# A change to a kernel

A Trainium2 kernel in raw Bass. Each change is traced through the code before it is run; then its result is given, and at the end why.

## The inputs

From the reference program:

~~~python
kernel_name = 'mk_perceiver_d2_seqx_r2_c9a521'
~~~

The reference program's inputs, by name, type and shape:

~~~text
x: float32 [8, 64, 512]
ctx_1024: float32 [8, 512, 512]
mask_BxS2_ik0: int32 [8, 512]
L0_xattn_ln_gamma: float32 [512]
L0_xattn_ln_beta: float32 [512]
L0_xattn_w_q: float32 [512, 1024]
L0_xattn_w_kv: float32 [512, 2048]
L0_xattn_w_out: float32 [1024, 512]
L0_xattn_b_out: float32 [512]
L0_xattn_gate: float32 [1]
L0_attn_Wq: float32 [512, 512]
L0_attn_Wk: float32 [512, 512]
L0_attn_Wv: float32 [512, 512]
L0_attn_Wo: float32 [512, 512]
L0_attn_W_gamma: float32 [16]
L0_attn_b_gamma: float32 [16]
L0_attn_W_lambda: float32 [16]
L0_attn_b_lambda: float32 [16]
L0_ffn_positions: int32 [512]
L0_ffn_theta: float32 [32]
L0_ffn_gamma1: float32 [512]
L0_ffn_gamma2: float32 [512]
L0_ffn_q_w: float32 [512, 1024]
L0_ffn_q_b: float32 [1024]
L0_ffn_k_w: float32 [512, 1024]
L0_ffn_k_b: float32 [1024]
L0_ffn_v_w: float32 [512, 1024]
L0_ffn_v_b: float32 [1024]
L0_ffn_o_w: float32 [1024, 512]
L0_ffn_o_b: float32 [512]
L0_ffn_router_w: float32 [512, 31]
L0_ffn_router_b: float32 [31]
L0_ffn_sh_w1: float32 [512, 512]
L0_ffn_sh_b1: float32 [512]
L0_ffn_sh_w2: float32 [512, 512]
L0_ffn_sh_b2: float32 [512]
L0_ffn_re_w1: float32 [31, 512, 512]
L0_ffn_re_b1: float32 [31, 512]
L0_ffn_re_w2: float32 [31, 512, 512]
L0_ffn_re_b2: float32 [31, 512]
L1_xattn_Wq: float32 [512, 512]
L1_xattn_bq: float32 [512]
L1_xattn_Wk: float32 [512, 512]
L1_xattn_bk: float32 [512]
L1_xattn_Wv: float32 [512, 512]
L1_xattn_bv: float32 [512]
L1_xattn_Wo: float32 [512, 512]
L1_xattn_bo: float32 [512]
L1_attn_Wq: float32 [512, 512]
L1_attn_Wk: float32 [512, 512]
L1_attn_Wv: float32 [512, 512]
L1_attn_Wo: float32 [512, 512]
L1_attn_Wig: float32 [512, 4]
L1_attn_big: float32 [4]
L1_attn_Wfg: float32 [512, 4]
L1_attn_bfg: float32 [4]
L1_attn_norm_w: float32 [4, 128]
L1_attn_Wdown: float32 [512, 512]
L1_ffn_gate_w: float32 [512, 16]
L1_ffn_gate_b: float32 [16]
L1_ffn_w1: float32 [16, 512, 704]
L1_ffn_b1: float32 [16, 704]
L1_ffn_w3: float32 [16, 512, 704]
L1_ffn_b3: float32 [16, 704]
L1_ffn_w2: float32 [16, 704, 512]
L1_ffn_b2: float32 [16, 512]
L1_ffn_sw1: float32 [512, 1408]
L1_ffn_sb1: float32 [1408]
L1_ffn_sw3: float32 [512, 1408]
L1_ffn_sb3: float32 [1408]
L1_ffn_sw2: float32 [1408, 512]
L1_ffn_sb2: float32 [512]
~~~

## The kernel

This version passes the check below. Parts that the changes do not touch are left out, as marked.

~~~python
from contextlib import ExitStack
import concourse.bass as bass
from concourse import mybir
import numpy as np
P = 128
F32 = mybir.dt.float32
F32R = mybir.dt.float32r
I32 = mybir.dt.int32
U32 = mybir.dt.uint32
ALU = mybir.AluOpType
ACT = mybir.ActivationFunctionType
AX_X = mybir.AxisListType.X
NSEQ, SEQ, DIM, CTX = 8, 64, 512, 512
TOK = NSEQ * SEQ
NT = TOK // P
KT = DIM // P
# ... lines 17 to 47 left out
        self.queue, self.emit, self.after = queue, emit, after
# ... lines 49 to 89 left out
            elif s.awaited:
                ins.then_inc(self.sem, 1)
            at += 1
        return at
    def _skip(self, eng, begin, end, seen):
        before, skipped = self.steps[begin].reached, self.steps[end].reached - self.steps[begin].reached
        if skipped:
            if before:
                eng.wait_ge(self.sem, before)
            eng.sem_inc(self.sem, skipped)
        streams = {}
        for s in self.steps[begin:end]:
            if isinstance(s, Transfer) and s.stand_in is None and not s.local:
                streams.setdefault(id(s.stream), []).append(s)
            elif isinstance(s, Transfer) and s.stand_in and self.steps[begin].inner:
                self._wait(eng, s.after, seen)
                s.stand_in(eng).then_inc(s.stream.sem, 16)
        for ts in streams.values():
            if ts[0].count > 16:
                eng.wait_ge(ts[0].stream.sem, ts[0].count - 16)
            eng.sem_inc(ts[0].stream.sem, 16 * len(ts))
class BeginIf(Step):
    inner = False
class EndIf(Step):
    pass
class Stream:
    def __init__(self, sem):
        self.sem, self.total = sem, 0
class Transfer(Step):
    def __init__(self, issuer, stream, emit, after):
        Step.__init__(self, stream, emit, after)
        stream.total += 16
        self.stream, self.count = stream, stream.total
        self.stand_in = None
        self.local = False
def transfer(issuer, stream, emit, *after):
    t = Transfer(issuer, stream, emit, [s for s in after if s is not None])
    for s in t.after:
        s.awaited = True
    issuer.steps.append(t)
    return t
class Ring:
    def __init__(self, buffers):
        self.buffers, self.read, self.n = buffers, [None] * len(buffers), 0
        self.closed = ()
    def take(self, i=None):
        if i is None:
            while self.n % len(self.buffers) in self.closed:
                self.n += 1
            i = self.n % len(self.buffers)
            self.n += 1
# ... lines 141 to 146 stand in the diff
        return ctx.enter_context(nc.sbuf_tensor(name, shape, dt))
    x = sbuf("x_tok", [P, NT, DIM])
    xn = sbuf("xn_tok", [P, NT, DIM])
    xnT = sbuf("xnT", [P, KT, TOK])
    cols = sbuf("cols", [P, NCOLS])
    rows = sbuf("rows", [P, NROWS])
    ident = sbuf("ident", [P, P])
    mask_ij = sbuf("mask_ij", [P, P])
    mask_ji = sbuf("mask_ji", [P, P])
    upto = sbuf("upto", [P, P])
    small = sbuf("small", [P, 1024])
    NW = 8
    SPLIT_SLOT = 4
    SPLIT_ARENA = (8 - (NW - SPLIT_SLOT)) * SLOT
    with nc.sbuf_tensor("below_split", [P, SPLIT_SLOT * SLOT], F32):
        with nc.sbuf_tensor("split", [P, 8, KT, DIM], F32R) as split:
            pass
    wmem = sbuf("weights", [P, NW * SLOT])
    wslots = [wmem[:, i * SLOT:(i + 1) * SLOT] for i in range(NW)]
    ARENA = 23424
    EXPERTS_END = ARENA - 4 * DIM - 3 * KT * CTX
    arena = sbuf("arena", [P, ARENA])
    banks = [ctx.enter_context(nc.psum_tensor(f"bank{i}", [P, 512], F32)) for i in range(8)]
    def sem(name):
        return ctx.enter_context(nc.semaphore(name))
    pe, dve, act, pool, sp = (Queue(sem("s_" + n)) for n in ("tensor", "vector", "scalar", "gpsimd", "sync"))
    compute = (pe, dve, act, pool)
    def col(name, j=0, n=1, lo=0, hi=P):
        a = COLS[name][0] + j
        return cols[lo:hi, a:a + n]
    def row(name, j=0, n=None):
        a, w = ROWS[name]
        return rows[:, a + j:a + j + (w if n is None else n)]
    def over_last(ap, n):
        return ap.unsqueeze(2).to_broadcast([ap.shape[0], ap.shape[1], n])
    def over_middle(ap, n):
        return ap.unsqueeze(1).to_broadcast([ap.shape[0], n, ap.shape[1]])
    class Layout:
        def __init__(self, first=0):
            self.at = first
        def __call__(self, *shape):
            n = 1
            for d in shape:
                n *= d
            assert self.at + n <= ARENA, (self.at, n)
            v = arena[:, self.at:self.at + n]
            self.at += n
            if len(shape) == 2:
                v = v.rearrange("p (a b) -> p a b", a=shape[0])
            if len(shape) == 3:
                v = v.rearrange("p (a b c) -> p a b c", a=shape[0], b=shape[1])
            return v
    def stage_end():
        last = [next(s for s in reversed(q.steps) if not isinstance(s, (BeginIf, EndIf))) for q in compute]
        fence.clear()
        fence.extend(last)
        for q in compute:
            q(lambda e: e.nop(), *last)
# ... lines 205 to 232 left out
    wring = Ring(wslots)
    class Weight:
        def __init__(self, name, chunk, slot=None):
            self.i, buf, read = wring.take(slot)
            assert read != "held", name
            self.view = buf.rearrange("p (k n) -> p k n", k=KT)
            src = A[name][chunk]
            self.landed = transfer(sp, wstreams[self.i], lambda e: e.dma_start(buf, src), read)
# ... lines 241 to 329 left out
    class FeatureMajor:
        def __init__(self, src, dst, ring, affine=False):
            self.src, self.dst, self.ring, self.affine = src, dst, ring, affine
            self.banks = [ring.take() for _ in range(KT)]
        def tile(self, i, written):
            for k, (_, bank, free) in enumerate(self.banks):
# ... lines 336 to 338 left out
        def finish(self):
            dst, done = self.dst, []
            for k, (bi, bank, _) in enumerate(self.banks):
# ... lines 342 to 350 left out
                done.append(c)
            return done
    def to_feature_major(src, dst, ring, written, affine=False):
# ... lines 354 to 370 left out
    def multiply_and_normalise(srcT, nk, weights, finish, norm, src, *after):
        written, normed = [], []
        f = FeatureMajor(src, xnT, Ring(banks[4:8]))
        for i, step in multiply(srcT, nk, weights, Ring(banks[0:3]), finish, *after):
# ... lines 375 to 382 left out
    def cross_attention(layer, head_dim, scale, load_weights, q_affine, masked, meanwhile=None):
# ... lines 384 to 386 left out
        L = Layout(SPLIT_ARENA)
        qT = L(tiles, TOK)
        kT1, v1 = L(KT, CTX), L(CTX // P, DIM)
        qblk = [L(P) for _ in range(2)]
        if layer == 1:
            assert L.at <= EXPERTS_END
            L = Layout(EXPERTS_END)
# ... lines 394 to 399 left out
        banks_p, banks_s = Ring(banks[0:3]), Ring(banks[3:5])
        banks_t, banks_o = Ring(banks[5:6]), Ring(banks[6:8])
# ... lines 402 to 416 left out
        def split_weights(part, name, w):
            for k in range(KT):
                a = split_tile(split_k if name == "k" else split_v, w.view, k, w.landed,
                               kv_read.get(part * NSEQ - 1), *entered)
            w.release(a)
            weights_split[name, part] = a
# ... lines 423 to 440 left out
        def kv_groups(c):
            done, part = [], c // NSEQ
            ctx2 = split_ctx[c % 2]
            def key_group(m):
                bi, bank, free = banks_p.take()
                s = multiply_split(bank, lambda a, k: split_k[a][:, k, m * P:(m + 1) * P],
                                   lambda b, k: ctx2[b][:, k, :], free, ctx_split[c], weights_split["k", part])
# ... lines 448 to 453 left out
                done.append(o)
                kv_read[c] = s
            def value_group(t):
                bi, bank, free = banks_p.take()
                s = multiply_split(bank, lambda a, k: ctx2[a][:, k, t * P:(t + 1) * P],
                                   lambda b, k: split_v[b][:, k, :], free, ctx_split[c], weights_split["v", part])
# ... lines 460 to 465 left out
                done.append(o)
                kv_read[c] = s
            kv_ready[c] = done
# ... lines 469 to 471 left out
        def plain_groups(ring):
            done = kv_ready[0] = []
            w_k, w_v = first_weights
            def key_group(m):
# ... lines 476 to 478 left out
                done.append(act(lambda e: e.activation(kT[0][:, m, :], bank[:, :], ACT.Identity, bias=col("bk", m)),
                                s, load_cols))
                ring.free(bi, done[-1])
            def value_group(t):
# ... lines 483 to 485 left out
                done.append(act(lambda e: e.copy(v[0][:, t, :], bank[:, :]), s))
                ring.free(bi, done[-1])
# ... lines 488 to 508 left out
        def attend(w_q, xnT_ready):
            zero = [pool(lambda e, z=z: e.memset(z, 0.0)) for z in qblk]
            q_done, s = [], None
            for m in range(tiles):
                bi, bank, free = banks_p.take()
                w = w_q[m // 4]
                s = project_into(bank[:, :], w, (m % 4) * P, P, lambda k: xnT[:, k, :], free, *xnT_ready)
                if q_affine:
                    c = act(lambda e, m=m, bank=bank: e.activation(qT[:, m, :], bank[:, :], ACT.Identity,
                                                                   bias=col("bq", m)), s, load_cols)
                else:
                    c = act(lambda e, m=m, bank=bank: e.copy(qT[:, m, :], bank[:, :]), s)
# ... lines 521 to 531 left out
            blk_ring, score_ring, prob_ring, probT_ring = Ring(qblk), Ring(scores), Ring(prob), Ring(probT)
            def unit_scores(c, u):
# ... lines 534 to 537 left out
                a = pool(lambda e: e.tensor_copy(blk[r0:r1, 0:SEQ], qT[r0:r1, tile, b * SEQ:(b + 1) * SEQ]),
                         q_done[tile], free, zero[ji])
                a = pool(lambda e: e.tensor_copy(blk[r1:r1 + head_dim, SEQ:P],
                                                 qT[r1:r1 + head_dim, tile, b * SEQ:(b + 1) * SEQ]),
# ... lines 542 to 582 left out
            def unit_values(c, u):
# ... lines 584 to 593 left out
                for h in range(2):
                    lo = r0 + h * head_dim
                    hi = lo + head_dim
                    dst = qT[lo:hi, tile, b * SEQ:(b + 1) * SEQ]
                    src = bank[lo:hi, h * SEQ:(h + 1) * SEQ]
                    if q_affine:
                        o = dve(lambda e, dst=dst, src=src, lo=lo, hi=hi: e.tensor_scalar(
                            dst, src, col("bv", m, 1, lo, hi), None, ALU.add), s, load_cols)
# ... lines 602 to 639 left out
            return qT, last_o
# ... lines 641 to 651 left out
    def self_attention_inputs(weights, feature_major, token_major, ring, xnT_ready):
        done = {}
        for n, dst in feature_major.items():
            w = weights[n]
            for m in range(KT):
                bi, bank, free = ring.take()
                s = project_into(bank[:, :], w, m * P, P, lambda k: xnT[:, k, :], free, *xnT_ready)
                c = act(lambda e, m=m, bank=bank, dst=dst: e.copy(dst[:, m, :], bank[:, :]), s)
                ring.free(bi, c)
                done[n] = c
            w.release(s)
        for n, dst in token_major.items():
            w = weights[n]
            for i in range(NT):
                bi, bank, free = ring.take()
                s = project_tokens(bank[:, :], lambda k, i=i: xnT[:, k, i * P:(i + 1) * P], w, 0, DIM, free,
                                   *xnT_ready)
                c = dve(lambda e, i=i, bank=bank, dst=dst: e.tensor_copy(dst[:, i, :], bank[:, :]), s)
                ring.free(bi, c)
                done[n] = c
            w.release(s)
        return done
# ... lines 674 to 679 left out
    class Experts:
        def __init__(self, layer, n, chosen, hidden_tiles, last_rows, L):
# ... lines 682 to 699 left out
            self.gather_ring = Ring(list(range(4)))
# ... lines 701 to 828 left out
        def run(self, weights, activate, L, first_weights, then=None, meanwhile=None):
# ... lines 830 to 837 left out
            ring_t, ring_up, ring_down = Ring(banks[0:2]), Ring(banks[2:6]), Ring(banks[6:8])
            gather_ring, out_ring, long_ring = self.gather_ring, Ring(list(range(3))), Ring(list(range(3)))
            tok_ring, hid_ring = Ring(self.tokT), Ring(self.hid)
            stage_end()
# ... lines 842 to 853 left out
            def transpose_rows(got, dst, free, gather_ring=gather_ring):
                gi, src, landed = got
                bi, bank, bfree = ring_t.take()
# ... lines 857 to 861 left out
                ring_t.free(bi, c)
                return c
            def up(ex, w_up, tokT, tok_ready, hid, hid_free, width):
                per_bank = 512 // width
                done = []
                for m0 in range(0, ht, per_bank):
# ... lines 868 to 876 left out
                    for m in ms:
                        o, r = (m - m0) * width, self.rows_of[m]
                        done.append(activate(hid[0:r, m, :], m, r, width, [b[0:r, o:o + width] for _, b, _ in got],
                                             [s for _, _, s in got], ex, hid_free))
                    for bi, _, _ in got:
                        ring_up.free(bi, done[-1])
                for w in w_up:
                    w.release(s)
                return done, s
# ... lines 886 to 911 left out
            for ex in range(self.n):
                w_up, w2 = first_weights[ex] if ex < len(first_weights) else weights(ex)
                hi, hid, hfree = hid_ring.take()
                done, s = up(ex, w_up, tokT, tok_ready, hid, hfree, P)
# ... lines 916 to 925 left out
                pend = (ex, 0, hid, 0, done, w2, hi)
# ... lines 927 to 948 left out
            def stored():
                return [t for t in out_ring.read if t is not None]
            first_stored = stored()
            with only_if(self.over[0:1, self.n:self.n + 1], self.over_ready):
# ... lines 953 to 957 left out
                for ex in range(self.n):
                    with only_if(self.over[0:1, ex:ex + 1], inner=True):
# ... lines 960 to 965 left out
                        done, _ = up(ex, w_up, self.tokT_long, tok_ready, self.hid_long, free, 3 * P)
                        for c in range(1, CHUNKS):
                            s = down(ex, c, self.hid_long, (c - 1) * P, done, w2, zeroed)
# ... lines 969 to 971 left out
            if meanwhile:
                meanwhile([next(s for s in reversed(q.steps) if not isinstance(s, (BeginIf, EndIf, Transfer)))
                           for q in (pe, act, dve)], first_stored + stored())
            combine(expert_out[layer], self.first_at, self.first_gate, gather_ring, self.gather_streams,
                        self.gather, then, *first_stored)
            return added
    def layer0_cross_attention():
        small_reset()
        def key_value_weights(part):
            return Weight("L0_xattn_w_kv", part), Weight("L0_xattn_w_kv", 2 + part)
        a = []
        def normalise():
            a.extend(transfer(sp, Stream(sem(f"s_x{i}")), lambda e, i=i: e.dma_start(x[:, i, :], A["x"][:, i, :]))
                     for i in range(NT))
            for slot, src in enumerate((x, xn)):
                scaled = [layer_statistics(i, src, slot, a[i]) for i in range(NT)]
                a[:] = [layer_scale(i, src, xn, slot, scaled[i]) for i in range(NT)]
        attend = cross_attention(0, 64, 64 ** -0.5, key_value_weights, False, False, normalise)
        w_q = [Weight("L0_xattn_w_q", c) for c in range(2)]
        load_late()
        xnT_ready = to_feature_major(xn, xnT, Ring(banks[4:8]), a, affine=True)
        oT, o_ready = attend(w_q, xnT_ready)
        w_out = [Weight("L0_xattn_w_out", c) for c in range(2)]
        tanh_gate = small_buf("tanh_gate", 1)
        tg = act(lambda e: e.activation(tanh_gate[:, :], row("gate"), ACT.Tanh), load_rows[0])
        def finish_gated(i, bank, s):
            a = dve(lambda e: e.tensor_tensor(xn[:, i, :], bank[:, :], row("b_out"), ALU.add), s, load_rows[0])
            return dve(lambda e: e.scalar_tensor_tensor(out=x[:, i, :], in0=xn[:, i, :], scalar=tanh_gate[:, 0:1],
                                                        in1=x[:, i, :], op0=ALU.mult, op1=ALU.add), a, tg)
        ready = multiply_and_normalise(oT, 8, w_out, finish_gated, lambda i, a: layer_norm(i, x, xn, 0, a), xn,
                                       o_ready)
        stage_end()
        return ready
    def layer0_linear_attention(ready):
        x_ready, xn_ready, xnT_ready = ready
        small_reset()
        W = {n: Weight("L0_attn_" + n, 0) for n in ("Wk", "Wq", "Wv", "Wo")}
        ring = Ring(banks)
        L = Layout()
        qT, vT, k_tok, yT = L(KT, TOK), L(KT, TOK), L(NT, DIM), L(KT, TOK)
        ksq = L(NT, DIM)
        done = self_attention_inputs(W, {}, {"Wk": k_tok}, ring, xnT_ready)
        G = NT * HEADS
        g = {n: small_buf("g_" + n, G) for n in ("n2", "rn", "sum", "kbar", "zg", "zl", "log", "one_rho", "L", "minus_L", "tmp")}
        def by_head(buf):
            return buf[:, :, :].rearrange("p i (h d) -> p (i h) d", h=HEADS)
        a = pool(lambda e: e.tensor_tensor(ksq[:, :, :], k_tok[:, :, :], k_tok[:, :, :], ALU.mult), done["Wk"])
        a = dve(lambda e: e.tensor_reduce(g["n2"][:, :], by_head(ksq), AX_X, ALU.add), a)
        a = act(lambda e: e.activation(g["rn"][:, :], g["n2"][:, :], ACT.Sqrt), a)
        a = dve(lambda e: e.tensor_scalar(g["rn"][:, :], g["rn"][:, :], 1e-12, None, ALU.max), a)
# ... lines 1022 to 1028 stand in the diff
            a = dve(lambda e: e.tensor_tensor(d3, s3, over_middle(row(w), NT), ALU.mult), a, load_rows[0])
            return dve(lambda e: e.scalar_tensor_tensor(out=d3, in0=d3, scalar=1.0 / 32, in1=over_middle(row(b), NT),
                                                        op0=ALU.mult, op1=ALU.add), a)
        b = gate_logit(g["zg"], "W_gamma", "b_gamma", a)
        a = gate_logit(g["zl"], "W_lambda", "b_lambda", a)
        a = act(lambda e: e.activation(g["zl"][:, :], g["zl"][:, :], ACT.Exp), a)
        b = act(lambda e: e.activation(g["zg"][:, :], g["zg"][:, :], ACT.Exp, scale=-1.0), b)
        a = dve(lambda e: e.tensor_scalar(g["zl"][:, :], g["zl"][:, :], 1.0, None, ALU.add), a)
        b = dve(lambda e: e.tensor_scalar(g["zg"][:, :], g["zg"][:, :], 1.0, None, ALU.add), b)
        a = dve(lambda e: e.tensor_tensor(g["tmp"][:, :], g["zl"][:, :], g["zg"][:, :], ALU.mult), a, b)
# ... lines 1039 to 1044 stand in the diff
        minus_ready = dve(lambda e, bank=bank: e.tensor_copy(g["minus_L"][:, :], bank[:, 0:G]), s)
        L_ready = dve(lambda e: e.tensor_scalar(g["L"][:, :], g["minus_L"][:, :], -1.0, None, ALU.mult), minus_ready)
# ... lines 1047 to 1053 stand in the diff
            for hm in range(KT):
                h = 4 * hm + j
                s = pe(lambda e, hm=hm, h=h: e.matmul(ybank[r:r + 32, hm * P:(hm + 1) * P],
                                                      k_tok[:, i, 32 * h:32 * h + 32], dec[:, hm, :],
                                                      start=True, stop=True), ready, k_ready, yfree)
            decay_ring.free(di, s)
            y_ready = act(lambda e: e.copy(yT[r:r + 32, :, i * P:(i + 1) * P],
                                           ybank[r:r + 32, :].rearrange("p (a b) -> p a b", a=KT)), s)
            ring_y.free(yi, y_ready)
            return y_ready
        def decayed(i, r, j, di, dec, ex, s2, ai, abank):
            a = dve(lambda e: e.tensor_tensor(dec, abank[:, :].rearrange("p (a b) -> p a b", a=KT), dec, ALU.mult),
                    ex, s2)
            ring_a.free(ai, a)
            return lambda: lambda: values(i, r, j, di, dec, a)
        def scores(i, j):
            r = 32 * j
            li, lbank, lfree = ring_l.take()
            for hm in range(KT):
                c = i * HEADS + 4 * hm + j
                s = broadcast_rows(lbank[:, hm * P:(hm + 1) * P], g["L"][:, c:c + 1], L_ready, lfree)
            ai, abank, afree = ring_a.take()
            for hm in range(KT):
                s2 = pe(lambda e, hm=hm: e.matmul(
                    abank[:, hm * P:(hm + 1) * P], vT[r:r + 32, hm, i * P:(i + 1) * P],
                    qT[r:r + 32, hm, i * P:(i + 1) * P], start=True, stop=True),
                        afree, done["Wq"], done["Wv"])
            di, dec, dfree = decay_ring.take()
            for hm in range(KT):
                c = i * HEADS + 4 * hm + j
                a = dve(lambda e, hm=hm, c=c: e.scalar_tensor_tensor(
                    out=dec[:, hm, :], in0=lbank[:, hm * P:(hm + 1) * P], scalar=g["minus_L"][:, c:c + 1],
                    in1=mask_ji[:, :], op0=ALU.add, op1=ALU.add), s, dfree, masks_ready, minus_ready)
            ring_l.free(li, a)
            ex = act(lambda e: e.activation(dec, dec, ACT.Exp), a)
            return lambda: decayed(i, r, j, di, dec, ex, s2, ai, abank)
        y_ready = pipeline([lambda i=i, j=j: scores(i, j) for i in range(NT) for j in range(4)])
        ready = multiply_and_normalise(yT, 4, [W["Wo"]], finish_plain, lambda i, a: rms_norm(
            i, xn, xn, row("gamma1"), layer_norm(i, x, xn, 0, a)), xn, y_ready)
        stage_end()
        return ready
    def layer0_self_attention(ready):
        x_ready, xn_ready, xnT_ready = ready
        small_reset()
        W = {n: Weight("L0_ffn_" + n, 0) for n in ("q1", "q2", "k1", "k2")}
        W_v = [Weight("L0_ffn_v", c) for c in range(2)]
        W_o = [Weight("L0_ffn_o", c) for c in range(2)]
        L = Layout()
        attn_out = xn
        q1, q2, k1, k2 = (L(KT, TOK) for _ in range(4))
        v_tok = L(NT, 2 * DIM)
        cos, sin, ang = L(SEQ), L(SEQ), L(SEQ)
        rope_ring = Ring([[L(DIM) for _ in range(4)]])
        soft_ring = Ring([L(KT, P) for _ in range(3)])
        probT_ring = Ring([L(KT, P) for _ in range(2)])
# ... lines 1109 to 1121 left out
            a = dve(lambda e: e.tensor_scalar(turns, turns, ROUND, None, ALU.add), a)
            a = dve(lambda e: e.tensor_scalar(turns, turns, -ROUND, None, ALU.add), a)
            src = ang
            for c in (C1, C2, C3):
                a = dve(lambda e, c=c, src=src: e.scalar_tensor_tensor(out=dst, in0=turns, scalar=-c, in1=src,
                                                                       op0=ALU.mult, op1=ALU.add), a)
                src = dst
            if shift:
                a = dve(lambda e: e.tensor_scalar(dst, dst, shift, None, ALU.add), a)
            a = dve(lambda e: e.tensor_scalar(dst, dst, PI, -PI, ALU.min, ALU.max), a)
            return act(lambda e: e.activation(dst, dst, ACT.Sin), a), a
        sin_ready, a = sine(sin, 0.0, ang_done)
        cos_ready, a = sine(cos, PI / 2, a)
        ring = Ring(banks)
        rope_cos, rope_sin = over_middle(cos, NSEQ), over_middle(sin, NSEQ)
        def by_seq(ap):
            return ap.rearrange("p (b s) -> p b s", b=NSEQ)
        for wa, wb, o1, o2, ba, bb in (("q1", "q2", q1, q2, "q_b1", "q_b2"), ("k1", "k2", k1, k2, "k_b1", "k_b2")):
            for m in range(KT):
                ai, abank, free = ring.take()
                s1 = project_into(abank[:, :], W[wa], m * P, P, lambda k: xnT[:, k, :], free, *xnT_ready)
                bi, bbank, free = ring.take()
                s2 = project_into(bbank[:, :], W[wb], m * P, P, lambda k: xnT[:, k, :], free, *xnT_ready)
                W[wa].release(s1)
                W[wb].release(s2)
                ri, (ta, tb, tc, td), rfree = rope_ring.take()
                e1 = act(lambda e, m=m, abank=abank, ta=ta, ba=ba: e.activation(ta, abank[:, :], ACT.Identity,
                                                                                bias=col(ba, m)), s1, rfree, load_cols)
                e2 = act(lambda e, m=m, bbank=bbank, tb=tb, bb=bb: e.activation(tb, bbank[:, :], ACT.Identity,
                                                                                bias=col(bb, m)), s2)
                ring.free(ai, e1)
                ring.free(bi, e2)
                c1 = dve(lambda e, m=m, o1=o1, ta=ta: e.tensor_tensor(by_seq(o1[:, m, :]), by_seq(ta), rope_cos,
                                                                      ALU.mult), e1, cos_ready)
                c2 = pool(lambda e, tb=tb, tc=tc: e.tensor_tensor(by_seq(tc), by_seq(tb), rope_sin, ALU.mult), e2,
                          sin_ready, rfree)
                c3 = dve(lambda e, m=m, o2=o2, ta=ta: e.tensor_tensor(by_seq(o2[:, m, :]), by_seq(ta), rope_sin,
                                                                      ALU.mult), e1, sin_ready)
                c4 = pool(lambda e, tb=tb, td=td: e.tensor_tensor(by_seq(td), by_seq(tb), rope_cos, ALU.mult), e2,
                          cos_ready)
                c5 = dve(lambda e, m=m, o1=o1, tc=tc: e.tensor_tensor(o1[:, m, :], o1[:, m, :], tc, ALU.subtract), c1,
                         c2)
                qk_ready = dve(lambda e, m=m, o2=o2, td=td: e.tensor_tensor(o2[:, m, :], o2[:, m, :], td, ALU.add), c3,
                               c4)
                rope_ring.free(ri, qk_ready)
        for i in range(NT):
            for n in range(2):
                bi, bank, free = ring.take()
                s = project_tokens(bank[:, :], lambda k, i=i: xnT[:, k, i * P:(i + 1) * P], W_v[n], 0, DIM, free,
                                   *xnT_ready)
# ... lines 1172 to 1181 stand in the diff
            si, sbank, sfree = ring_s.take()
            for hm in range(KT):
                for half, (qq, kk) in enumerate(((q1, k1), (q2, k2))):
                    s = pe(lambda e, hm=hm, qq=qq, kk=kk, half=half: e.matmul(
                        sbank[:, hm * P:(hm + 1) * P], qq[r:r + 32, hm, i * P:(i + 1) * P],
                        kk[r:r + 32, hm, i * P:(i + 1) * P], start=(half == 0), stop=(half == 1)),
                           sfree, qk_ready)
            pi, pr, pfree = soft_ring.take()
            s3 = sbank[:, :].rearrange("p (a b) -> p a b", a=KT)
            a = dve(lambda e: e.tensor_tensor(pr, s3, mask_q, ALU.add), s, pfree)
            ring_s.free(si, a)
            a = dve(lambda e: e.tensor_reduce(mx[:, u, :], pr, AX_X, ALU.max), a)
            a = dve(lambda e: e.tensor_scalar(mx[:, u, :], mx[:, u, :], -(64 ** -0.5), None, ALU.mult), a)
            for hm in range(KT):
                ex = act(lambda e, hm=hm: e.activation(pr[:, hm, :], pr[:, hm, :], ACT.Exp, bias=mx[:, u, hm:hm + 1],
                                                       scale=64 ** -0.5, accum_out=sm[:, u, hm:hm + 1]), a)
            return lambda: normalised(i, j, u, pi, pr, ex)
        def normalised(i, j, u, pi, pr, ex):
            a = dve(lambda e: e.reciprocal(sm[:, u, :], sm[:, u, :]), ex)
            a = pool(lambda e: e.tensor_tensor(pr, pr, over_last(sm[:, u, :], P), ALU.mult), a)
            return lambda: transposed(i, j, pi, pr, a)
        def transposed(i, j, pi, pr, a):
            ti, tbank, tfree = ring_t.take()
            for hm in range(KT):
                s = pe(lambda e, hm=hm: e.transpose(tbank[:, hm * P:(hm + 1) * P], pr[:, hm, :], ident[:, :]), a,
                       tfree)
            soft_ring.free(pi, s)
            qi, pt, qfree = probT_ring.take()
            c = act(lambda e: e.copy(pt, tbank[:, :].rearrange("p (a b) -> p a b", a=KT)), s, qfree)
            ring_t.free(ti, c)
            return lambda: attended(i, j, qi, pt, c)
        def attended(i, j, qi, pt, c):
            oi, obank, ofree = ring_o.take()
            r = (j % 2) * 64
            for hm in range(KT):
                h = 4 * hm + j
                s = pe(lambda e, hm=hm, h=h: e.matmul(obank[r:r + 64, hm * P:(hm + 1) * P],
                                                      v_tok[:, i, 64 * h:64 * h + 64], pt[:, hm, :],
                                                      start=True, stop=True), c, ofree, v_ready)
            probT_ring.free(qi, s)
            o3 = oT[r:r + 64, j // 2::2, i * P:(i + 1) * P]
            vb = cols[r:r + 64, COLS["v_b"][0] + j // 2:COLS["v_b"][0] + 8:2]
            o = dve(lambda e: e.tensor_tensor(o3, obank[r:r + 64, :].rearrange("p (a b) -> p a b", a=KT),
                                              over_last(vb, P), ALU.add), s)
            ring_o.free(oi, o)
            return o
        o_ready = pipeline([lambda n=n: scores(n, n // 4, n % 4) for n in range(NT * 4)])
        def finish_attention(i, bank, s):
            a = dve(lambda e: e.tensor_tensor(attn_out[:, i, :], bank[:, :], xn[:, i, :], ALU.add), s)
            return dve(lambda e: e.tensor_tensor(attn_out[:, i, :], attn_out[:, i, :], row("o_b"), ALU.add), a)
# ... lines 1232 to 1234 left out
        stage_end()
        return ready
    def layer0_experts(ready):
# ... lines 1238 to 1247 left out
        def key_value_weights(part):
            return Weight("L1_xattn_Wk", part, KV_SLOTS[0]), Weight("L1_xattn_Wv", part, KV_SLOTS[1])
        plain_groups, enter, attend = cross_attention(1, 32, 32 ** -0.5, key_value_weights, True, True)
        L = Layout()
        attn_out, an, anT = xn, L(NT, DIM), xnT
        ring = Ring(banks)
        for i in range(NT):
# ... lines 1255 to 1257 left out
            x_ready = pool(lambda e, i=i: e.tensor_tensor(x[:, i, :], x[:, i, :], row("sh_b2"), ALU.add), a)
        experts = Experts(0, E0, TOP0, HT0, P, L)
        gates_ready = experts.route(router_w, row("router_b"), anT, anT_ready, Ring(banks[7:8]))
# ... lines 1261 to 1263 left out
        up_ring, down_ring = Ring(banks[0:4]), Ring(banks[4:8])
# ... lines 1265 to 1291 left out
        f = FeatureMajor(xn, xnT, Ring(banks[4:8]))
        X = {}
        groups = []
        def second_context(steps, stores):
            groups.extend(enter(steps, stores))
            X["Wq"] = Weight("L1_xattn_Wq", 0)
# ... lines 1298 to 1307 left out
        xnT_ready = f.finish()
        stage_end()
        return X, attend, xnT_ready
    def layer1_cross_attention(ready):
        X, attend, xnT_ready = ready
        small_reset()
        oT, o_ready = attend([X["Wq"]], xnT_ready)
        X["Wo"] = Weight("L1_xattn_Wo", 0)
        def finish_bias(i, bank, s):
            a = dve(lambda e: e.tensor_tensor(xn[:, i, :], bank[:, :], row("bo"), ALU.add), s)
            return dve(lambda e: e.tensor_tensor(x[:, i, :], xn[:, i, :], x[:, i, :], ALU.add), a)
        ready = multiply_and_normalise(oT, 4, [X["Wo"]], finish_bias, lambda i, a: layer_norm(i, x, xn, 0, a), xn,
                                       o_ready)
        stage_end()
        return ready
    def layer1_lstm(ready):
        x_ready, xn_ready, xnT_ready = ready
        small_reset()
        W = {n: Weight("L1_attn_" + n, 0) for n in ("Wq", "Wk", "Wv", "Wo", "Wifg", "Wdown")}
        L = Layout()
        qT, kT, v_tok, o_tok, h_tok = L(4, TOK), L(4, TOK), L(NT, DIM), L(NT, DIM), L(NT, DIM)
        ring = Ring(banks)
        NH, CAP = 4, 15.0
        ifg = small_buf("ifg", NT, 8)
        bi, bank, free = ring.take()
        for i in range(NT):
            s = project_tokens(bank[:, i * 8:(i + 1) * 8], lambda k, i=i: xnT[:, k, i * P:(i + 1) * P], W["Wifg"], 0, 8,
                               free, *xnT_ready)
        W["Wifg"].release(s)
        b3 = bank[:, 0:8 * NT].rearrange("p (i x) -> p i x", i=NT)
        a = dve(lambda e: e.tensor_tensor(ifg, b3, over_middle(row("b_ifg"), NT), ALU.add), s)
        ring.free(bi, a)
        a = act(lambda e: e.activation(ifg, ifg, ACT.Tanh, scale=1.0 / CAP), a)
        ifg_ready = dve(lambda e: e.tensor_scalar(ifg, ifg, CAP, None, ALU.mult), a)
        lsf = small_buf("lsf", NT, NH)
        a = act(lambda e: e.activation(lsf, ifg[:, :, 4:8], ACT.Exp, scale=-1.0), ifg_ready)
        a = dve(lambda e: e.tensor_scalar(lsf, lsf, 1.0, None, ALU.add), a)
        a = act(lambda e: e.activation(lsf, lsf, ACT.Ln), a)
        bi, bank, free = ring.take()
        s = pe(lambda e, bank=bank: e.matmul(bank[:, 0:NT * NH], upto[:, :], lsf.rearrange("p i h -> p (i h)"),
                                             start=True, stop=True), a, free)
        nlf, gj = small_buf("nlf", NT, NH), small_buf("gj", NT, NH)
        nlf_ready = dve(lambda e, bank=bank: e.tensor_copy(nlf.rearrange("p i h -> p (i h)"), bank[:, 0:NT * NH]), s)
        ring.free(bi, nlf_ready)
        gj_ready = dve(lambda e: e.tensor_tensor(gj, ifg[:, :, 0:4], nlf, ALU.add), nlf_ready)
        done = self_attention_inputs(W, {"Wq": qT, "Wk": kT}, {"Wv": v_tok}, ring, xnT_ready)
        gated = []
        for i in range(NT):
            bi, bank, free = ring.take()
            s = project_tokens(bank[:, :], lambda k, i=i: xnT[:, k, i * P:(i + 1) * P], W["Wo"], 0, DIM, free)
            o_done = act(lambda e, i=i, bank=bank: e.activation(o_tok[:, i, :], bank[:, :], ACT.Sigmoid), s)
            ring.free(bi, o_done)
# ... lines 1360 to 1368 stand in the diff
        mask_h = over_middle(mask_ij[:, :], NH)
        def gates_and_scores(i):
            gi, gbank, gfree = ring_g.take()
            for h in range(NH):
                s = broadcast_rows(gbank[:, h * P:(h + 1) * P], gj[:, i, h:h + 1], gj_ready, gfree)
            si, sbank, sfree = ring_s.take()
            for h in range(NH):
                s2 = pe(lambda e, h=h: e.matmul(sbank[:, h * P:(h + 1) * P], qT[:, h, i * P:(i + 1) * P],
                                                kT[:, h, i * P:(i + 1) * P], start=True, stop=True),
                        sfree, done["Wq"], done["Wk"])
            di, D, dfree = D_ring.take()
            g3, s3 = (b[:, :].rearrange("p (a b) -> p a b", a=NH) for b in (gbank, sbank))
            a = dve(lambda e: e.tensor_tensor(D, g3, mask_h, ALU.add), s, dfree)
            ring_g.free(gi, a)
            a = dve(lambda e: e.tensor_reduce(top[:, i, :], D, AX_X, ALU.max), a)
            a = dve(lambda e: e.tensor_scalar(top[:, i, :], top[:, i, :], -1.0, None, ALU.mult), a)
            for h in range(NH):
                d = act(lambda e, h=h: e.activation(D[:, h, :], D[:, h, :], ACT.Exp, bias=top[:, i, h:h + 1]), a)
            a = dve(lambda e: e.tensor_tensor(gate_top[:, i, :], top[:, i, :], nlf[:, i, :], ALU.add), a)
            m = act(lambda e: e.activation(gate_top[:, i, :], gate_top[:, i, :], ACT.Exp), a)
            return lambda: weighted(i, di, D, si, s3, d, m, s2)
        def weighted(i, di, D, si, s3, d, m, s2):
            ci, C, cfree = C_ring.take()
            a = dve(lambda e: e.scalar_tensor_tensor(out=C, in0=s3, scalar=128 ** -0.5, in1=D, op0=ALU.mult,
                                                     op1=ALU.mult), d, s2, cfree)
            c_ready = a
            D_ring.free(di, a)
            ring_s.free(si, a)
            a = dve(lambda e: e.tensor_reduce(row_sum[:, i, :], C, AX_X, ALU.add), a)
            a = dve(lambda e: e.scalar_tensor_tensor(out=norm[:, i, :], in0=row_sum[:, i, :], scalar=-1.0,
                                                     in1=row_sum[:, i, :], op0=ALU.mult, op1=ALU.max), a)
            a = dve(lambda e: e.tensor_tensor(norm[:, i, :], norm[:, i, :], gate_top[:, i, :], ALU.max), a, m)
            a = dve(lambda e: e.tensor_scalar(norm[:, i, :], norm[:, i, :], 1e-6, None, ALU.add), a)
            rn = dve(lambda e: e.reciprocal(norm[:, i, :], norm[:, i, :]), a)
            return lambda: transposed(i, ci, C, c_ready, rn)
        def transposed(i, ci, C, c_ready, rn):
            ti, tbank, tfree = ring_t.take()
            for h in range(NH):
                s = pe(lambda e, h=h: e.transpose(tbank[:, h * P:(h + 1) * P], C[:, h, :], ident[:, :]), c_ready,
                       tfree)
            C_ring.free(ci, s)
            ui, CT, ufree = CT_ring.take()
            c = act(lambda e: e.copy(CT, tbank[:, :].rearrange("p (a b) -> p a b", a=NH)), s, ufree)
            ring_t.free(ti, c)
            return lambda: hidden(i, ui, CT, c, rn)
        def hidden(i, ui, CT, c, rn):
            hi, hbank, hfree = ring_h.take()
            for h in range(NH):
                s = pe(lambda e, h=h: e.matmul(hbank[:, h * P:(h + 1) * P], CT[:, h, :],
                                               v_tok[:, i, h * P:(h + 1) * P], start=True, stop=True), c, hfree,
                       done["Wv"])
# ... lines 1420 to 1423 left out
            ring_h.free(hi, a)
# ... lines 1425 to 1440 left out
        hT_ready = to_feature_major(h_tok, hT, Ring(banks[0:4]), ho_ready)
        ready = multiply_and_normalise(hT, 4, [W["Wdown"]], finish_plain, lambda i, a: layer_norm(i, x, xn, 0, a), xn,
                                       *hT_ready)
        stage_end()
        return ready
    def layer1_experts(ready):
        x_ready, a, xnT_ready = ready
        small_reset()
        gate_w = Weight("gate_w", 0)
        L = Layout()
        ring = Ring(banks)
# ... lines 1452 to 1456 left out
        ring1 = Ring(slots1)
        class Expert1Weight:
            def __init__(self, name, ex):
                self.i, buf, read = ring1.take()
                assert read != "held", name
                if name == "w2":
                    self.view = buf.rearrange("p (k n) -> p k n", k=HT1)
                    full = (HT1 - 1) * DIM
                    transfer(sp, streams1[self.i], lambda e: e.dma_start(buf[:, 0:full], A["L1_w2_full"][ex]), read,
                             *entered)
                    self.landed = transfer(sp, streams1[self.i], lambda e: e.dma_start(
                        buf[0:LAST1, full:full + DIM], A["L1_w2_last"][ex]), read, *entered)
                else:
                    n = KT * INTER1
                    self.view = buf[:, 0:n].rearrange("p (k n) -> p k n", k=KT)
                    self.landed = transfer(sp, streams1[self.i], lambda e: e.dma_start(
                        buf[:, 0:n], A["L1_" + name][ex]), read, *entered)
# ... lines 1474 to 1481 left out
        gates_ready = experts.route(gate_w, row("gate_b"), xnT, xnT_ready, Ring(banks[7:8]))
# ... lines 1483 to 1486 left out
        up_ring, down_ring = Ring(banks[0:4]), Ring(banks[4:8])
# ... lines 1488 to 1490 left out
        hid_ring = Ring([L(TOK) for _ in range(NHID)])
        shared_silu = [L(TOK) for _ in range(3)]
        silu_ring = Ring(shared_silu)
        def hidden_tile(w1, w3, j, b1, b3):
# ... lines 1495 to 1501 left out
            hi, h, hfree = hid_ring.take()
# ... lines 1503 to 1506 left out
            return hi, h, c2, s2
        def down1(parts):
            for i in range(NT):
                bi, bank, free = down_ring.take()
                for n, (hi, h, ready, w2, j) in enumerate(parts):
# ... lines 1512 to 1514 left out
                    if i == NT - 1:
                        hid_ring.free(hi, s)
# ... lines 1517 to 1522 left out
        for gidx in range(3):
# ... lines 1524 to 1528 left out
            for j in range(4 if gidx < 2 else 3):
                t = 4 * gidx + j
                hi, h, ready, s = hidden_tile(w1, w3, j, col("sb1", t), col("sb3", t))
                parts.append((hi, h, ready, w2, j))
# ... lines 1533 to 1545 left out
        L = Layout(mark)
        expert_silu = Ring([L(3 * P) for _ in range(3)])
# ... lines 1548 to 1585 left out
def lay_out(I):
# ... lines 1587 to 1604 left out
    for n in ("Wq", "Wk", "Wv", "Wo"):
# ... lines 1606 to 1663 left out
~~~

## The check

Each version is built for the chip and then run in the instruction-level simulator with its race detector on. The run must end, and the outputs must be finite and agree with the reference within bounds. A version can fail by a data race, a semaphore race, a deadlock, NaN or inf, wrong values, a read of memory that it has not written, or a refusal by the build. The simulator fills memory that was never written with NaN and refuses most reads of bytes that still belong to an earlier tile.

## Change 1, to the kernel above

~~~diff
--- before.py
+++ after.py
@@ -141,6 +141,10 @@
         return i, self.buffers[i], self.read[i]
     def free(self, i, step):
         self.read[i] = step
+    def part(self, lo, hi):
+        ring = Ring(self.buffers[lo:hi])
+        ring.read = self.read[lo:hi]
+        return ring
 def build_program(nc, A, out_dram):
     ctx = ExitStack()
     def sbuf(name, shape, dt=F32):
@@ -1022,7 +1026,7 @@
         a = dve(lambda e: e.reciprocal(g["rn"][:, :], g["rn"][:, :]), a)
         k_ready = dve(lambda e: e.tensor_tensor(by_head(k_tok), by_head(k_tok), over_last(g["rn"], 32), ALU.mult), a)
         a = dve(lambda e: e.tensor_reduce(g["sum"][:, :], by_head(k_tok), AX_X, ALU.add), k_ready)
-        done = self_attention_inputs(W, {"Wq": qT, "Wv": vT}, {}, ring, xnT_ready)
+        done = self_attention_inputs(W, {"Wq": qT}, {}, ring, xnT_ready)
         def gate_logit(dst, w, b, a):
             d3 = dst[:, :].rearrange("p (i h) -> p i h", i=NT)
             s3 = g["sum"][:, :].rearrange("p (i h) -> p i h", i=NT)
@@ -1039,6 +1043,7 @@
         b = dve(lambda e: e.reciprocal(g["one_rho"][:, :], g["tmp"][:, :]), a)
         b = dve(lambda e: e.tensor_scalar(g["one_rho"][:, :], g["one_rho"][:, :], -1.0, 1.0, ALU.mult, ALU.add), b)
         a = act(lambda e: e.activation(g["log"][:, :], g["tmp"][:, :], ACT.Ln), a)
+        done.update(self_attention_inputs(W, {"Wv": vT}, {}, ring, xnT_ready))
         bi, bank, free = ring.take()
         s = pe(lambda e, bank=bank: e.matmul(bank[:, 0:G], upto[:, :], g["log"][:, :], start=True, stop=True), a, free,
                upto_ready)
@@ -1047,7 +1052,7 @@
         ring.free(bi, minus_ready)
         k_ready = pool(lambda e: e.tensor_tensor(by_head(k_tok), by_head(k_tok), over_last(g["one_rho"], 32), ALU.mult),
                        b, k_ready)
-        ring_a, ring_l, ring_y = Ring(banks[0:3]), Ring(banks[3:6]), Ring(banks[6:8])
+        ring_a, ring_l, ring_y = ring.part(0, 3), ring.part(3, 6), ring.part(6, 8)
         decay_ring = Ring([L(KT, P) for _ in range(4)])
         def values(i, r, j, di, dec, ready):
             yi, ybank, yfree = ring_y.take()
@@ -1172,10 +1177,9 @@
                 v_ready = act(lambda e, i=i, n=n, bank=bank: e.copy(v_tok[:, i, n * DIM:(n + 1) * DIM], bank[:, :]), s)
                 ring.free(bi, v_ready)
                 W_v[n].release(s)
-        stage_end()
         oT = L(8, TOK)
         mx, sm = small_buf("mx", 4, 4), small_buf("sm", 4, 4)
-        ring_s, ring_t, ring_o = Ring(banks[0:3]), Ring(banks[3:5]), Ring(banks[5:8])
+        ring_s, ring_t, ring_o = ring.part(0, 3), ring.part(3, 5), ring.part(5, 8)
         mask_q = over_middle(mask_ij[:, :], KT)
         def scores(n, i, j):
             r, u = 32 * j, n % 4
@@ -1360,9 +1364,8 @@
             gated.append(pool(lambda e, i=i: e.tensor_tensor(o_tok[:, i, :], o_tok[:, i, :], row("norm_w"), ALU.mult),
                               o_done, load_rows[0]))
         W["Wo"].release(s)
-        stage_end()
         D_ring, C_ring, CT_ring = (Ring([L(NH, P) for _ in range(2)]) for _ in range(3))
-        ring_g, ring_s, ring_t, ring_h = Ring(banks[0:2]), Ring(banks[2:4]), Ring(banks[4:6]), Ring(banks[6:8])
+        ring_g, ring_s, ring_t, ring_h = (ring.part(2 * i, 2 * i + 2) for i in range(4))
         top, gate_top, row_sum, norm = (small_buf(n, NT, NH) for n in ("top", "gate_top", "row_sum", "norm"))
         head_stats = small_buf("head_stats", NT * NH, 6)
         head_mv, head_rstd = small_buf("head_mv", NT * NH, 2), small_buf("head_rstd", NT * NH)
~~~

### Trace

1. The diff, hunk by hunk.
 - `Ring.part(lo, hi)`: a new ring over a slice of the buffers, with the matching slice of `read`.
 - Linear attention, first edit: the projection call keeps only `"Wq": qT`.
 - Linear attention, second edit: `done.update(self_attention_inputs(W, {"Wv": vT}, ...))` follows the Ln, on the same `ring`.
 - Linear attention, third edit: `ring_a`, `ring_l`, `ring_y` become parts (0,3), (3,6), (6,8) of `ring`.
 - Self attention: the middle `stage_end()` goes; `ring_s`, `ring_t`, `ring_o` become parts (0,3), (3,5), (5,8).
 - LSTM: the middle `stage_end()` goes; four parts of two banks replace fresh rings.

2. `part`. `Ring(self.buffers[lo:hi])` gives n = 0, `closed = ()` and a `read` list of hi-lo entries, then `ring.read = self.read[lo:hi]` copies the last readers. Index 0 of part(3,6) is bank 3 with bank 3's reader. Could a later `free` on the parent be lost? The copy is taken at the call. In linear attention `ring.free(bi, minus_ready)` precedes it; in self attention the last free is `ring.free(bi, v_ready)`; in the LSTM it is `ring.free(bi, o_done)`. No printed use of the parent ring follows any of these calls, so nothing is lost.

3. Linear attention, bank count. Wk takes banks 0-3 (DVE copies), Wq takes 4-7 (ACT copies), Wv takes 0-3 again and receives the Wk copies as `free`. The next `ring.take()` gives bank 4, whose reader is a Wq ACT copy; the prefix matmul waits on `free`. These are the same banks as before the move. At the split, banks 0-3 hold Wv's ACT copies, bank 4 `minus_ready`, and 5-7 Wq's copies. First trip: `broadcast_rows` on bank 3 receives `lfree`, the score matmul on bank 0 receives `afree`; trip 2 takes banks 4 and 1; trip 4 returns to 3 and 0 with the trip 1 readers. ring_y starts at bank 6 with its Wq reader. No bank is written under an open read.

4. Does `done` still carry everything? The Wk entry is consumed by the `ksq` multiply before `done` is rebound. Rebinding gives Wq, and `update` adds Wv. The score matmuls wait on `done["Wq"], done["Wv"]`, and the dictionary is complete before `pipeline` runs. Each entry is the last ACT copy of its projection; the Trainium skill's PSUM page states the ScalarE queue is strict FIFO, and its tensor engine page repeats this, so the last copy's count covers the earlier ones. Closed.

5. Could the move make a cycle? PE runs Wk, Wq, Wv, then the prefix matmul on `g["log"]`. Wv waits on its weight, `xnT_ready` and Wk's DVE copies. ACT reaches Wv's copies after Sqrt, the two Exps and Ln; these wait on DVE gate work fed by `k_tok` and rows. None of that waits on Wv. The prefix matmul waits on Ln, which sits before Wv's copies on ACT. Every edge points back in construction order. The SP loads were issued as Wk, Wq, Wv, Wo and keep that order; `w.release(s)` for Wv is recorded before the next layer asks for slots.

6. `xnT` is read by Wv. Its next writer is in `multiply_and_normalise`, behind later PE work. MATMULs complete in program order by the tensor engine page, so an evacuation that waits on a later transpose is behind Wv's reads. `vT` is a separate Layout region and nothing else is printed there.

7. Self attention, space and aliasing without the fence. Arena columns: q1, q2, k1, k2 take 8192; `v_tok` 4096, total 12288; cos, sin, ang 192, total 12480; rope 2048, total 14528; soft 1536, total 16064; probT 1024, total 17088; pos, turns 128, total 17216; oT 4096, total 21312, under 23424. Does oT land on bytes that a projection or rope still uses? The one `L` keeps advancing, so it does not. The previous layer is closed by its own final `stage_end()`.

8. Self attention, banks. The q/k loops take 16 banks (two full rounds) and V takes 8, so banks 0-7 each end with one V ACT copy as reader. scores trip 0 takes bank 0 with V group 0's copy, trip 1 bank 1, trip 3 bank 0 with the DVE add. transposed starts at bank 3 and attended at bank 5, passing `tfree` and `ofree`. A PE write waits for the last read of each bank.

9. Self attention, data. Score matmuls wait on `qk_ready`, the last DVE add, for k, m = 3. Is o1 covered too? The c5 of each m is earlier on DVE, which the skill calls strict FIFO. All q and k parts therefore stand. `attended` waits on `v_ready`, the sixteenth-column-half copy of i = 3, n = 1, after the other seven on ACT. An error in that wording: there are eight copies, i = 0..3 by n = 0..1, and `v_ready` is the eighth; the conclusion holds.

10. Self attention, constants the fence might have covered. The output add reads `v_b` from `cols` and waits only on `s`. Does DVE know that `cols` landed? The first e1 on ACT waits `load_cols`, and c1 on DVE waits e1, so the order is transitive. `mask_ij` and `ident` were made before the preceding layer's end fence or used behind `masks_ready`. `sm` and `mx` are new small buffers; their reuse at n+4 is unaltered.

11. LSTM, banks. Gate inputs take bank 0, the prefix matmul bank 1, Wq and Wk banks 2-7, 0, 1, Wv banks 2-5, Wo banks 6, 7, 0, 1. Readers at the split: 0, 1 `o_done` of i = 2, 3; 2-5 DVE copies; 6, 7 `o_done` of i = 0, 1. ring_g gets 0-1, ring_s 2-3, ring_t 4-5, ring_h 6-7. All first takes pass `gfree`, `sfree`, `tfree`, `hfree`; trip 2 returns to the first bank with the DVE or ACT reader from trip 0. The generator is unpacked at once, with `i` 0..3.

12. LSTM, data. qT and kT: `done["Wq"], done["Wk"]`. gj: `gj_ready`. v_tok: `done["Wv"]` in `hidden`. `nlf` is read on DVE after `gj_ready` already waited `nlf_ready` there. The gate_top read by `norm` waits `m`. `D_ring`, `C_ring`, `CT_ring` lie at columns 10240 to 13312, untouched earlier in the layer.

13. LSTM, `o_tok`. Pool multiplies it by `norm_w`, and the steps are collected in `gated`. The removed fence ordered those writes ahead of any reader; the reader is in the left-out part around 1420-1440. The printed code shows the list being kept per i, but not the wait that uses it. The deciding line is left out and no fault can be laid on it.

14. Steps removed with the fences. The nops wait only on last steps, and `fence` is refreshed by each layer's final `stage_end()`. The printed users of ordering at layer starts therefore see newer steps. How left-out lines read `fence` inside these two layers is not shown.

15. Weighing. No bank, arena, operand or ordering fault appears in the printed lines. The riskiest new access is the first score matmul of self attention on bank 0 directly behind the V projections, closed by `ring.read = self.read[lo:hi]` and `sfree`. What remains is the `o_tok` reader after the LSTM fence, which would be a data race if `gated` were not awaited. The forecast is a pass.

Verdict before the run: it passes the check (chance of passing: 84 in 100).

### Result

The version passed the check.

## Why change 1 passed

A near version failed with a data race:

~~~text
PsumBankConflict: PSUM bank conflict (core 0): PE WRITE(bank3) and the earlier Activation READ(bank3) both use PSUM bank 3, partitions 0-31, and nothing orders them: the earlier instruction is Activation instruction #312 and engine PE is only synchronized with Activation instructions through #308.
Prior Instruction I-19408 : ACT TensorCopy wait:S[s_tensor]>=346 out=[dt.float32@arena_set+3584:[[23424, 128], [1, 512]]] in=[dt.float32@bank3_set:[[512, 128], [1, 512]]]  update:S[s_scalar]++1
[cut]
~~~

From that version to this one:

~~~diff
--- before.py
+++ after.py
@@ -142,4 +142,8 @@
     def free(self, i, step):
         self.read[i] = step
+    def part(self, lo, hi):
+        ring = Ring(self.buffers[lo:hi])
+        ring.read = self.read[lo:hi]
+        return ring
 def build_program(nc, A, out_dram):
     ctx = ExitStack()
@@ -1049,5 +1053,5 @@
         k_ready = pool(lambda e: e.tensor_tensor(by_head(k_tok), by_head(k_tok), over_last(g["one_rho"], 32), ALU.mult),
                        b, k_ready)
-        ring_a, ring_l, ring_y = Ring(banks[0:3]), Ring(banks[3:6]), Ring(banks[6:8])
+        ring_a, ring_l, ring_y = ring.part(0, 3), ring.part(3, 6), ring.part(6, 8)
         decay_ring = Ring([L(KT, P) for _ in range(4)])
         def values(i, r, j, di, dec, ready):
@@ -1174,8 +1178,7 @@
                 ring.free(bi, v_ready)
                 W_v[n].release(s)
-        stage_end()
         oT = L(8, TOK)
         mx, sm = small_buf("mx", 4, 4), small_buf("sm", 4, 4)
-        ring_s, ring_t, ring_o = Ring(banks[0:3]), Ring(banks[3:5]), Ring(banks[5:8])
+        ring_s, ring_t, ring_o = ring.part(0, 3), ring.part(3, 5), ring.part(5, 8)
         mask_q = over_middle(mask_ij[:, :], KT)
         def scores(n, i, j):
@@ -1362,7 +1365,6 @@
                               o_done, load_rows[0]))
         W["Wo"].release(s)
-        stage_end()
         D_ring, C_ring, CT_ring = (Ring([L(NH, P) for _ in range(2)]) for _ in range(3))
-        ring_g, ring_s, ring_t, ring_h = Ring(banks[0:2]), Ring(banks[2:4]), Ring(banks[4:6]), Ring(banks[6:8])
+        ring_g, ring_s, ring_t, ring_h = (ring.part(2 * i, 2 * i + 2) for i in range(4))
         top, gate_top, row_sum, norm = (small_buf(n, NT, NH) for n in ("top", "gate_top", "row_sum", "norm"))
         head_stats = small_buf("head_stats", NT * NH, 6)
~~~

The easiest place to break is the first `broadcast_rows` of linear attention. The change moves Wv's projection after Ln. Its four ACT copies into `vT` from banks 0-3 then follow the Ln on ACT, while the prefix matmul on PE, and through it `L_ready`, waits on nothing later on ACT than Ln.

The near version used `Ring(banks[3:6])`, whose `read` starts as None, so the broadcast into bank 3 waited on nothing later than Ln. The message fits exactly. ACT #312 writes arena+3584, which is 2048 + 3*512, the m = 3 tile of `vT`, and it reads bank 3. PE was synchronized only through #308. The four Wv copies are then 309 to 312, with Ln likely #308.

Before the change, Wv's copies preceded Ln on the FIFO ScalarE queue, so waiting for Ln covered them. Now `ring.read = self.read[lo:hi]`, reached through `ring.part(3, 6)`, hands the m = 3 copy over as `lfree`. Banks 0-2 are also covered by `done["Wv"]` on the score matmul.

The rule, from the message and the PSUM page, is that a PE write and an ACT read of the same bank and quadrant must be ordered. `part` also carries the readers where the middle `stage_end()` was removed; the near run shows nothing about those places.

On a chip. No chip run of this version is shown, and a pass in the simulator leaves that open.

The trace in hindsight. The forecast was right. Step 3 decided it: banks 0-3 hold Wv's ACT copies and `broadcast_rows` receives `lfree`. Its bank walk and the arena sums (21312 and 13312) recount correctly, and step 9 corrects its own "sixteenth" to the eighth copy.

Step 15 names self attention's bank 0 as riskiest, while the near run failed at linear attention's bank 3. Step 3 never says why `L_ready` alone had stopped being enough.

Steps 6, 13 and 14 rested on left-out lines, and step 10's claim on `mask_ij` and `ident` on a guess. The pass settles for the simulator that the reader of `o_tok` is ordered.

To carry over. When work is moved past the instruction a later wait relies on, or a fence is removed, check whether a fresh `Ring` over the same banks forgets their last readers, and whether the first write into each bank still waits on them.
